# A change to a kernel

A Trainium2 kernel in raw Bass. Each change is traced through the code before it is run; then its result is given, and at the end why.

## The inputs

The reference program's inputs, by name, type and shape:

~~~text
L0_attn_x: float32 [1, 2048, 128]
L0_attn_q_w: float32 [128, 128]
L0_attn_k_w: float32 [128, 128]
L0_attn_v_w: float32 [128, 128]
L0_attn_o_w: float32 [128, 128]
L0_attn_o_b: float32 [128]
L0_attn_unity_scale: float32 []
L0_ffn_W_exp: float32 [128, 512]
L0_ffn_b_exp: float32 [512]
L0_ffn_up_weights: float32 [9, 256, 2, 2]
L0_ffn_up_bias: float32 [512]
L0_ffn_down_weights: float32 [9, 256, 2, 2]
L0_ffn_W_con: float32 [512, 128]
L0_ffn_b_con: float32 [128]
L0_ffn_down_bias: float32 [128]
~~~

## The kernel

This version passes the check below. Parts that the changes do not touch are left out, as marked.

~~~python
from contextlib import ExitStack
import numpy as np
import concourse.bass as bass
from concourse import mybir
F32 = mybir.dt.float32
I32 = mybir.dt.int32
BF16 = mybir.dt.bfloat16
ACT = mybir.ActivationFunctionType
ALU = mybir.AluOpType
AX = mybir.AxisListType
P = 128
S = 2048
NT = S // P
QB = 512
NB = S // QB
TB = QB // P
HID = 512
NC = HID // P
STAGES = 9
NH = 16
D = 8
G = 4
NG = NH // G
STRIDE = 4
LOCAL = 8
KEYS = S // STRIDE
NCH = KEYS // P
PARTS = 3
PROD = PARTS * PARTS * D
ROWS = PROD + PARTS
UPN = NC * (2 ** STAGES // NC * 2 - 2)
DNN = 24 + 2 ** STAGES * 2 - 8
SLOT_LOADS = PARTS + 3
W = 64
WIN = 3 * (W + 2 * LOCAL) // 4
WSTEP = 3 * W // 4
PADK = 3 * LOCAL // 4
LK = 3 * S // 4 + 32
TK = 3 * P // 4
BW = (TB - 1) * TK + P
VC = 32
V1 = D + 1
VSW = 3 * V1
VLW = 2 * V1
XLW = 3 * S // 4 + 16
BIG = -1.0e30
EPS = 1e-5
SAFE = 40.0
SC = 2 * QB
NSTEP = 9
def program(nc, x, q_w, k_w, v_w, o_w, o_b, unity, w_exp_t, b_exp, up_near, up_far, up_b, dn_w, w_con, b_con, dn_b,
# ... lines 52 to 55 left out
    with ctx:
        def sb(name, shape, dt=F32):
            return ctx.enter_context(nc.sbuf_tensor(name, shape, dt))
        def sem(name):
            return ctx.enter_context(nc.semaphore(name))
        q_st = nc.dram_tensor("q_parts", [NB, PARTS, PARTS, P, QB], BF16, kind="Internal").ap()
        ks_st = nc.dram_tensor("k_strided_parts", [NCH, PARTS, P, P], BF16, kind="Internal").ap()
        kl_st = nc.dram_tensor("k_local_parts", [PARTS, P, LK], BF16, kind="Internal").ap()
        m_st = nc.dram_tensor("neg_max_by_query", [PARTS, NB, NH * TB, P], BF16, kind="Internal").ap()
        X = sb("resid", [P, NT, P])
        XN = sb("xnorm", [P, 2, TB, P])
        XT = sb("xnorm_t", [P, QB])
        GH = sb("gelu_h", [P, NC, QB])
        UPW = sb("up_folded", [P, HID])
        WT = sb("w_exp_t_sb", [P, NC, P])
        WUP = sb("up_near_sb", [P, UPN])
        WUF = sb("up_far_sb", [P, HID])
        WDN = sb("down_stages_sb", [P, DNN])
        DNW = sb("down_folded", [P, NC, P])
        WCON = sb("w_con_sb", [P, NC, P])
        ARENA = sb("probs_all", [P, 10 * SC])
        BEX = sb("b_exp_sb", [P, NC])
        UBC = sb("up_bias_sb", [P, NC])
        BUP = sb("bias_up", [P, NC])
        ONE = sb("ones", [P, P])
        YB = sb("ffn_bias", [P, 2, P])
        OBB = sb("o_bias", [P, P])
        STAT = sb("stats", [P, NT, 6])
        MV = sb("mean_var", [P, NT, 2])
        VE = sb("var_eps", [P, NT])
        RS = sb("rstd", [P, NT])
        ID = sb("ident_sb", [P, P])
        IDB = sb("identb_sb", [P, P], BF16)
        MK = sb("mask_k_sb", [P, TB + 2, W])
        MQ = sb("mask_q_sb", [P, NT, WIN], BF16)
        QW = sb("q_w_sb", [P, P])
        KW = sb("k_w_sb", [P, P])
        VW = sb("v_w_sb", [P, P])
        OW = sb("o_w_sb", [P, P])
        UN = sb("unity_sb", [P, 1])
        SG = sb("sigm", [P, 4])
        QK = [ARENA[:, o:o + 2 * QB] for o in (0, 2 * QB)]
        QKR = ARENA[:, 4 * QB:6 * QB]
        QKP = [ARENA[:, o:o + 3 * QB].bitcast(BF16).rearrange("p (i s) -> p i s", i=PARTS) for o in (6 * QB, 9 * QB)]
        SOF, LOF = QB, QB + P
        VS = sb("v_strided", [P, NCH, NH * VSW + VC - VLW])
        VL = sb("v_local", [P, NT, NH * VLW + VC - VLW])
        ZB = sb("zerosb", [P, LK - PADK - 3 * S // 4], BF16)
        XN2 = sb("xnorm2", [P, TB, P])
        XT2 = sb("xnorm2_t", [P, QB])
        XTS = sb("xnorm2_t_strided", [P, NB, P])
        XTL = sb("xnorm2_t_local", [P, XLW])
        RSN = sb("rstd_tmp", [P, NT])
        SQ = sb("squares", [P, 2 * QB], BF16)
        HS = sb("head_sel_sb", [P, 32], BF16)
        NM = sb("norms", [64, NB])
        NX = sb("norms_max", [64, 1])
        FLT = sb("bound_row", [1, 64])
        FLP = sb("bound_products", [1, NH + 1])
        FLAG = sb("bounded", [1, 1], mybir.dt.int32)
        KS = sb("k_strided", [ROWS, NCH, NH, P], BF16)
        QS = sb("q_slots", [ROWS, NG, G, QB], BF16)
        KL = sb("k_local", [ROWS, NG, G, BW], BF16)
        PE_ = ARENA[:, 0:8 * SC].rearrange("p (a h c q) -> p a h c q", a=2, h=G, c=2)
        PL = ARENA[:, 8 * SC:9 * SC].rearrange("p (h t q) -> p h t q", h=G, t=TB)
        OS = sb("o_sb", [P, QB // 2])
        RD = sb("rden", [P, 2, G, 2])
        CT = sb("ctx_rows", [P, TB, P])
        CTT = sb("ctx_t", [P, QB])
        MXS = sb("max_strided", [P, NH, TB])
        MXL = sb("max_local", [P, NH, TB])
        MX = sb("neg_max", [P, NH, TB])
        MT = sb("neg_max_t", [NH * TB, P])
        MR = sb("neg_max_rest", [NH * TB, P])
        MP = sb("neg_max_parts", [NH * TB, PARTS, P], BF16)
        PS = ctx.enter_context(nc.psum_tensor("ps", [P, 8, 512], F32))
# ... lines 132 to 170 left out
        ks_out = [sem(f"ks_out{b}") for b in range(NB)]
        kl_out = [sem(f"kl_out{b}") for b in range(NB)]
        q_out = [sem(f"q_out{b}") for b in range(NB)]
        pl_ready = sem("pl_ready")
        sig = sem("sig")
        ld_ks = [sem(f"ld_ks{b}") for b in range(NB)]
        ld_mq = sem("ld_mq")
        sq_done = sem("sq_done")
        nm_ps = sem("nm_ps")
        nm_step = sem("nm_step")
        bt_ps = sem("bt_ps")
        flag_set = sem("flag_set")
        mx_ps = sem("mx_ps")
        mx_red = sem("mx_red")
        mx_step = sem("mx_step")
        mt_ps = sem("mt_ps")
        mt_step = sem("mt_step")
        mx_out = sem("mx_out")
        ld_q = [sem(f"ld_q{g}") for g in range(NG)]
        s_ps = sem("s_ps")
        p_ready = sem("p_ready")
        pv_half = sem("pv_half")
        o_ps = sem("o_ps")
        o_sb = sem("o_sb")
        ot_ps = sem("ot_ps")
        o_den = sem("o_den")
        o_ctx = sem("o_ctx")
        ct_ps = sem("ct_ps")
        ct_sb = sem("ct_sb")
        op_ps = sem("op_ps")
        x2_done = sem("x2_done")
        one_set = sem("one_set")
        qtr_part = sem("qtr_part")
        qtr_ready = sem("qtr_ready")
        xtl_zero = sem("xtl_zero")
        bup_set = sem("bup_set")
        obias_added = sem("obias_added")
        def levels(n, at):
            out, size = [], n
            while size <= NC * HID:
                out.append(ARENA[:, at:at + size])
                at += size
                size *= 2
            return out
        UPB = [WUP[:, 0:2 * NC]] + levels(4 * NC, 0)
        def pairs_of(b):
            return range(max(0, TB * b - 1), TB * b + TB - (b < NB - 1))
        DNB = [WDN[:, 0:2 * NC]] + levels(4 * NC, 2 * NC * HID)
        block = ctx.enter_context(nc.Block())
        @block.sync
        def _(sp):
# ... lines 222 to 237 left out
            sp.dma_start(m_st, zeros_q).then_inc(pads_out, 16)
            sp.dma_start(KS[PROD:ROWS, :, :, :], ones_s).then_inc(pads_out, 16)
            sp.wait_ge(zero_set, 1)
            for a, n in ((0, PADK), (PADK + 3 * S // 4, LK - PADK - 3 * S // 4)):
                sp.dma_start(kl_st[:, :, a:a + n].rearrange("j p k -> p j k"),
                             ZB[:, None, 0:n].to_broadcast([P, PARTS, n])).then_inc(pads_out, 16)
            sp.wait_ge(pads_out, 16 * 4)
            def load_strided(b):
                sp.wait_ge(ks_out[b], 16)
                for i in range(PARTS):
                    sp.dma_start(KS[i * PARTS * D:(i + 1) * PARTS * D, b, :, :].rearrange("r h k -> r (h k)"),
                                 ks_st[b].rearrange("j (d h) k -> (j d) (h k)", h=NH)).then_inc(ld_ks[b], 16)
            def load_q(it, g, done):
                src = q_st[it].rearrange("i j (d h) s -> (i j d) h s", h=NH)[:, G * g:G * (g + 1), :]
                sp.dma_start(QS[0:PROD, g, :, :], src).then_inc(done, 16)
            def load_k(it, g, done):
                keys = kl_st.rearrange("j (d h) s -> (j d) h s", h=NH)[:, G * g:G * (g + 1), it * 3 * P:it * 3 * P + BW]
                for i in range(PARTS):
                    sp.dma_start(KL[i * PARTS * D:(i + 1) * PARTS * D, g, :, :], keys).then_inc(done, 16)
            def load_max(it, g, done):
                sp.dma_start(QS[PROD:ROWS, g, :, :],
                             m_st[:, it, G * g * TB:(G * g + G) * TB, :].rearrange("i (h t) c -> i h (t c)", h=G)
                             ).then_inc(done, 16)
            def load_ones(it, g):
                hs = slice(G * g, G * g + G)
                sp.dma_start(KL[PROD:ROWS, g, :, :], ones_l[:, hs, it * 3 * P:it * 3 * P + BW]).then_inc(ld_q[g], 16)
            for b in range(NB):
                sp.wait_ge(split, 4 * b + 4)
                sp.dma_start(ks_st[b].rearrange("j p k -> p j k"), QKP[b % 2][:, :, SOF:LOF]).then_inc(ks_out[b], 16)
                sp.dma_start(kl_st[:, :, PADK + 3 * P * b:PADK + 3 * P * (b + 1)].rearrange("j p k -> p j k"),
                             QKP[b % 2][:, :, LOF:2 * QB]).then_inc(kl_out[b], 16)
                for j in range(PARTS):
                    sp.dma_start(q_st[b, :, j].rearrange("i p s -> p i s"), QKP[b % 2][:, :, 0:QB]).then_inc(q_out[b], 16)
                if b == 0:
                    for g in range(NG):
                        load_max(0, g, ld_q[g])
                        load_ones(0, g)
                if b == 1:
                    load_strided(0)
                    sp.wait_ge(q_out[0], 16 * PARTS)
                    for g in range(NG):
                        load_q(0, g, ld_q[g])
# ... lines 280 to 290 left out
            with sp.If(sp.value_load(FLAG[0:1, 0:1], min_val=0, max_val=1) == 0):
# ... lines 292 to 295 left out
                for b in range(NB):
                    sp.wait_ge(q_out[b], 16 * PARTS)
                for it in range(NB):
                    if it:
# ... lines 300 to 314 left out
            for b in range(NB):
                sp.wait_ge(q_out[b], 16 * PARTS)
            for it in range(1, NB):
                for g in range(NG):
# ... lines 319 to 328 left out
        def _(pool):
            pool.memset(ZB[:, :], 0.0).then_inc(zero_set, 1)
            pool.memset(XTL[:, 0:PADK], 0.0).then_inc(xtl_zero, 1)
            pool.memset(XTL[:, PADK + 3 * S // 4:XLW], 0.0).then_inc(xtl_zero, 1)
            pool.memset(VS[:, :, :], 0.0).then_inc(v_zero, 1)
            pool.memset(VL[:, :, :], 0.0).then_inc(v_zero, 1)
            pool.wait_ge(v_zero, 2)
            pool.memset(VS[:, :, 0:NH * VSW].rearrange("p c (h k) -> p c h k", h=NH)[:, :, :, V1 + D:V1 + D + 1], 1.0).then_inc(v_ones, 1)
            for r in range(2):
                pool.wait_ge(v_ones, r + 1)
# ... lines 339 to 346 left out
        def _(pe):
            def transpose_block(b):
                pe.wait_ge(xn_ready, b + 1)
                if b:
                    pe.wait_ge(xt_ready, b)
                for t in range(TB):
                    mm = pe.transpose(PS[:, 0, t * P:(t + 1) * P], XN[:, b % 2, t, :], ID[:, :])
                mm.then_inc(xt_ps, 1)
            def ffn_up(b, chunks=range(NC)):
                pe.wait_ge(xt_ready, b + 1)
                if 2 <= b < NB:
                    pe.wait_ge(qk_ready, 3 * (b - 1))
                    pe.wait_ge(v_ready, 3 * (b - 1))
                for c in chunks:
                    if b % NB:
                        pe.wait_ge(g_ready, NC * (b - 1) + c + 1)
                    pe.matmul(PS[:, 1 + c, :], UPW[:, c * P:(c + 1) * P], XT[:, :], start=True, stop=True).then_inc(h_ps, 1)
            pe.wait_ge(one_set, 1)
            pe.wait_ge(ld_uf, 16 * NC)
# ... lines 366 to 390 left out
            def ffn_down(b):
                if b == 0:
                    pe.wait_ge(dnw_sb, 1)
                pe.wait_ge(g_ready, NC * (b + 1))
                if b % NB:
                    pe.wait_ge(y_done, b)
                for t in range(TB):
                    for c in range(NC):
                        mm = pe.matmul(PS[:, 5, t * P:(t + 1) * P], GH[:, c, t * P:(t + 1) * P], DNW[:, c, :],
                                       start=(c == 0), stop=(c == NC - 1))
                mm.then_inc(y_ps, 1)
            def turn_rows(b):
                pe.wait_ge(qx_ready, b + 1)
                if b:
                    pe.wait_ge(qtr_ready, b)
                for t in range(TB):
                    natural = PS[:, 6, :].rearrange("p (a t r q) -> p a r t q", a=2, t=2, r=2)[:, t // 2, t % 2]
                    mm = pe.transpose(natural, XN2[:, t, :], ID[:, :])
                mm.then_inc(qt_ps, 1)
            def qkv(b):
                pe.wait_ge(qt_ready, b + 1)
                if b:
                    pe.wait_ge(qk_ready, 3 * b)
                    pe.wait_ge(v_ready, 3 * b)
                pe.matmul(PS[:, 1, :], QW[:, :], XT2[:, :], start=True, stop=True).then_inc(qkv_ps, 1)
                pe.wait_ge(qtr_part, b + 1)
                pe.matmul(PS[:, 2, 0:P], KW[:, :], XTS[:, b, :], start=True, stop=True)
                pe.wait_ge(qtr_ready, b + 1)
                pe.matmul(PS[:, 2, P:QB], KW[:, :], XTL[:, PADK + 3 * P * b:PADK + 3 * P * (b + 1)], start=True, stop=True).then_inc(qkv_ps, 1)
                pe.wait_ge(xtl_zero, 2)
                pe.wait_ge(g_ready, NC * min(b + 2, NB))
                mm = pe.matmul(PS[:, 3, 0:P], XTS[:, b, :], VW[:, :], start=True, stop=True)
                for n, t in enumerate(pairs_of(b), 1):
                    for r in range(2):
                        mm = pe.matmul(PS[r * W:(r + 1) * W, 3 + n // TB, n % TB * P:(n % TB + 1) * P],
                                       XTL[:, (2 * t + r) * WSTEP:(2 * t + r) * WSTEP + W], VW[:, :], start=True, stop=True)
                mm.then_inc(qkv_ps, 1)
            def norm_sums(b):
                pe.wait_ge(sq_done, b + 1)
                if b:
                    pe.wait_ge(nm_step, b)
                for c in range(2):
                    mm = pe.matmul(PS[32 * c:32 * c + 32, 7, :], HS[:, :], SQ[:, QB * c:QB * (c + 1)], start=True, stop=True,
                                   skip_group_check=True)
                mm.then_inc(nm_ps, 1)
            for b in range(NB + 1):
# ... lines 437 to 451 left out
            pe.wait_ge(nm_step, NB + 1)
            pe.transpose(PS[0:1, 7, 0:64], NX[:, :], ID[0:64, 0:64]).then_inc(bt_ps, 1)
            pe.wait_ge(qk_ready, 3 * NB)
            pe.wait_ge(v_ready, 3 * NB)
            pe.wait_ge(flag_set, 1)
            with pe.If(pe.value_load(FLAG[0:1, 0:1], min_val=0, max_val=1) == 0):
                for b in range(NB):
                    pe.wait_ge(ld_ks[b], 16 * PARTS)
                for it in range(NB):
                    pe.wait_ge(ld_mq, 16 * (PARTS + 1) * NG * (it + 1))
                    for t in range(TB):
                        for j in range(NG + 1):
                            n = 5 * TB * it + 5 * t + j
                            if n >= 2:
                                pe.wait_ge(mx_red, n - 1)
                            if n == 20 * it and it:
                                pe.wait_ge(mt_step, 5 * it)
                            half = 4 * (n % 2)
                            if j < NG:
                                for h in range(G):
                                    mm = pe.matmul(PS[:, half + h, :], QS[0:PROD, j, h, t * P:(t + 1) * P],
                                                   KS[0:PROD, :, G * j + h, :], start=True, stop=True)
                            else:
                                for c in range(2):
                                    pe.matmul(PS[:, half + c, 0:8 * WIN], IDB[:, :],
                                              MQ[:, TB * it + t:TB * it + t + 1, :].to_broadcast([P, 8, WIN]),
                                              start=True, stop=False, skip_group_check=True)
                                    for h in range(8):
                                        hh = 8 * c + h
                                        for w in range(2):
                                            q0 = t * P + w * W
                                            k0 = (2 * t + w) * WSTEP
                                            mm = pe.matmul(PS[w * W:(w + 1) * W, half + c, h * WIN:(h + 1) * WIN],
                                                           QS[0:PROD, hh // G, hh % G, q0:q0 + W],
                                                           KL[0:PROD, hh // G, hh % G, k0:k0 + WIN],
                                                           start=False, stop=(h == 7), skip_group_check=True)
                            mm.then_inc(mx_ps, 1)
                    pe.wait_ge(mx_step, 2 * (it + 1))
                    pe.transpose(PS[0:NH * TB, 0, 0:P], MX[:, :, :].rearrange("p h t -> p (h t)"), ID[:, :]).then_inc(mt_ps, 1)
                pe.wait_ge(mt_step, 5 * NB)
                pe.wait_ge(mx_red, 5 * TB * NB)
                pe.wait_ge(ld_mq, 16 * ((PARTS + 1) * NG * NB + (PARTS + 2) * NG))
            pe.end_ifs()
            def scores(it, g, s):
                k = NSTEP * g + s
                if it or k >= 3:
                    pe.wait_ge(p_ready, NSTEP * NG * it + k - 2 if k >= 3 else NSTEP * NG * it)
                b0 = 2 * (k % 3)
                if s < 8:
                    pair, h = s // G, s % G
                    for c in range(2):
                        ch = 2 * pair + c
                        mm = pe.matmul(PS[:, b0 + c, :], KS[:, ch, G * g + h, :], QS[:, g, h, :],
                                       start=True, stop=True)
                else:
                    for h in range(G):
                        for t in range(TB):
                            for r in range(2):
                                w = 2 * t + r
                                mm = pe.matmul(PS[r * W:(r + 1) * W, b0 + h // 2, (h % 2 * TB + t) * W:(h % 2 * TB + t + 1) * W],
                                               KL[:, g, h, w * WSTEP:w * WSTEP + W], QS[:, g, h, w * W:(w + 1) * W], start=True, stop=True)
                mm.then_inc(s_ps, 1)
            def values(it, g, pair, c):
                n = NG * it + g
                if pair == 0 and c == 0:
                    pe.wait_ge(p_ready, NSTEP * n + 4)
                    if n:
                        pe.wait_ge(o_sb, n)
                if pair == 1 and c == 0:
                    pe.wait_ge(p_ready, NSTEP * n + 8)
                for r in range(2):
                    for h in range(G):
                        at = VSW * (G * g + h) + V1 * (1 - r)
                        probs = PE_[:, pair, h, c, :].rearrange("p (t r q) -> p r t q", t=TB, r=2)[:, r]
                        mm = pe.matmul(PS[VC * h:VC * (h + 1), 6, 0:QB // 2], VS[:, 2 * pair + c, at:at + VC], probs,
                                       start=(pair == 0 and c == 0 and r == 0), stop=False, skip_group_check=True)
                if c == 1:
                    mm.then_inc(pv_half, 1)
            def values_local(it, g):
                n = NG * it + g
                pe.wait_ge(pl_ready, n + 1)
                for t in range(TB):
                    for h in range(G):
                        at = VLW * (G * g + h)
                        mm = pe.matmul(PS[VC * h:VC * (h + 1), 6, t * W:(t + 1) * W], VL[:, TB * it + t, at:at + VC],
                                       PL[:, h, t, :], start=False, stop=True, skip_group_check=True)
                mm.then_inc(o_ps, 1)
            def turn(it, g):
                n = NG * it + g
                pe.wait_ge(o_sb, n + 1)
                if n:
                    pe.wait_ge(o_ctx, 2 * n)
                if g == 0 and it:
                    pe.wait_ge(x2_done, it)
                for t in range(2):
                    mm = pe.transpose(PS[:, 7, t * P:(t + 1) * P], OS[:, t * P:(t + 1) * P], ID[:, :])
                mm.then_inc(ot_ps, 1)
            def ctx_turn(it):
                pe.wait_ge(o_ctx, 2 * NG * (it + 1))
                for t in range(TB):
                    mm = pe.transpose(PS[:, 7, t * P:(t + 1) * P], CT[:, t, :], ID[:, :])
                mm.then_inc(ct_ps, 1)
            def project(it):
                pe.wait_ge(ct_sb, it + 1)
                for t in range(TB):
                    mm = pe.matmul(PS[:, 7, t * P:(t + 1) * P], CTT[:, t * P:(t + 1) * P], OW[:, :], start=True, stop=True)
                mm.then_inc(op_ps, 1)
            for it in range(NB):
                for g in range(NG):
                    before = (it, g - 1) if g else (it - 1, NG - 1) if it else None
                    pe.wait_ge(ld_q[g], 16 * SLOT_LOADS * (it + 1))
                    for s in range(NSTEP):
                        if it == 0 and g == 0 and s in (0, G):
                            for c in range(2):
                                pe.wait_ge(ld_ks[2 * (s // G) + c], 16 * PARTS)
                        scores(it, g, s)
                        if before and s == 2:
                            values(*before, 1, 0)
                            values(*before, 1, 1)
                        if before and s == 4:
                            values_local(*before)
                        if s == 6:
                            values(it, g, 0, 0)
                        if before and s == (7 if g else 5):
                            turn(*before)
                        if s == 7 and it and g == 0:
                            ctx_turn(it - 1)
                        if s == 7:
                            values(it, g, 0, 1)
                        if s == 8 and it and g == 0:
                            project(it - 1)
            values(NB - 1, NG - 1, 1, 0)
            values(NB - 1, NG - 1, 1, 1)
            values_local(NB - 1, NG - 1)
            transpose_block(NB)
            turn(NB - 1, NG - 1)
            ffn_up(NB)
            ctx_turn(NB - 1)
            project(NB - 1)
            for b in range(NB, 2 * NB):
                if b > NB:
                    ffn_up(b)
                if b < 2 * NB - 1:
                    transpose_block(b + 1)
                ffn_down(b)
        @block.scalar
        def _(act):
            for r in range(NC):
                act.dma_start(WUF[32 * r:32 * r + 1, :], up_far[r:r + 1, :]).then_inc(ld_uf, 16)
            act.dma_start(WT[:, :, :], w_exp_t.rearrange("(c p) d -> p c d", p=P)).then_inc(ld_wt, 16)
            act.dma_start(UN[:, :], unity[None, :].partition_broadcast(P).rearrange("p a b -> p (a b)")).then_inc(ld_un, 16)
            act.dma_start(BEX[:, :], b_exp).then_inc(ld_un, 16)
            act.dma_start(UBC[:, :], up_b).then_inc(ld_un, 16)
            act.dma_start(ID[:, :], ident).then_inc(ld_id, 16)
            act.wait_ge(ld_un, 16 * 3)
            act.activation(SG[:, 0:1], UN[:, :], ACT.Exp, scale=-1.0).then_inc(sig, 1)
            def operand(b):
                act.wait_ge(xt_ps, b + 1)
                if b:
                    act.wait_ge(h_ps, NC * b)
                act.activation(XT[:, :], PS[:, 0, :], ACT.Copy).then_inc(xt_ready, 1)
            def gelu(b):
                for c in range(NC):
                    act.wait_ge(h_ps, NC * b + c + 1)
                    if b and c == 0:
                        act.wait_ge(y_ps, b)
                    if b == 0 and c == 0:
                        act.wait_ge(bup_set, 1)
                    act.activation(GH[:, c, :], PS[:, 1 + c, :], ACT.Gelu, bias=BUP[:, c:c + 1]).then_inc(g_ready, 1)
            def qkv(b):
                q, sk, lk = QK[b % 2][:, 0:QB], QK[b % 2][:, SOF:LOF], QK[b % 2][:, LOF:2 * QB]
                act.wait_ge(qt_ps, b + 1)
                if b:
# ... lines 625 to 636 left out
                act.activation(sk, PS[:, 2, 0:P], ACT.Copy).then_inc(qk_ready, 1)
                act.activation(lk, PS[:, 2, P:QB], ACT.Copy).then_inc(qk_ready, 1)
                act.wait_ge(qkv_ps, 3 * b + 3)
                vps = PS[:, 3:5, :].rearrange("p a b -> p (a b)")
                n = len(pairs_of(b))
                act.activation(VS[:, b, 0:NH * VSW].rearrange("p (h k) -> p h k", h=NH)[:, :, V1:V1 + D],
                               vps[:, 0:P].rearrange("p (h d) -> p h d", d=D), ACT.Copy).then_inc(v_ready, 1)
                for r in range(2):
                    rows, ts = slice(r * W, (r + 1) * W), slice(pairs_of(b)[0], pairs_of(b)[0] + n)
                    act.activation(VL[rows, ts, 0:NH * VLW].rearrange("p t (h k) -> p t h k", h=NH)[:, :, :, r * V1:r * V1 + D],
                                   vps[rows, P:(n + 1) * P].rearrange("p (t h d) -> p t h d", t=n, d=D), ACT.Copy).then_inc(v_ready, 1)
            act.wait_ge(sig, 3)
# ... lines 649 to 659 left out
                    operand(b + 1)
                if b == 1:
                    act.wait_ge(v_ones, 3)
                if b >= 1:
                    qkv(b - 1)
            act.wait_ge(sig, 4)
            act.activation(SG[:, 3:4], SG[:, 0:1], ACT.Exp).then_inc(sig, 1)
            for b in range(NB):
                act.wait_ge(ks_out[b], 16)
            for b in range(NB):
                act.wait_ge(kl_out[b], 16)
            for b in range(NB):
                act.wait_ge(q_out[b], 16 * PARTS)
            for it in range(NB):
                for g in range(NG):
                    u = NG * it + g
                    for s in range(NSTEP):
                        k = NSTEP * g + s
                        act.wait_ge(s_ps, NSTEP * u + s + 1)
                        b0 = 2 * (k % 3)
                        if s < 8:
                            pair, h = s // G, s % G
                            if u and h == 0:
                                act.wait_ge(pv_half, 2 * (u - 1) + pair + 1)
                            act.activation(PE_[:, pair, h, :, :], PS[:, b0:b0 + 2, :], ACT.Exp).then_inc(p_ready, 1)
                        else:
                            if u:
                                act.wait_ge(o_ps, u)
                            act.activation(PL[:, :, :, :].rearrange("p h t q -> p (h t q)"),
                                           PS[:, b0:b0 + 2, :].rearrange("p a b -> p (a b)"), ACT.Exp).then_inc(p_ready, 1)
            act.wait_ge(sig, 5)
            act.activation(SG[:, 3:4], SG[:, 0:1], ACT.Gelu).then_inc(sig, 1)
            operand(NB)
            for b in range(NB, 2 * NB):
                gelu(b)
                if b < 2 * NB - 1:
                    operand(b + 1)
        @block.vector
        def _(dve):
            lnc = [0]
            def ln_link(ins):
                lnc[0] += 1
                ins.then_inc(ln_step, 1)
            def ln_next(ins):
                ln_link(ins)
                dve.wait_ge(ln_step, lnc[0])
            def moments(a, n):
                for t in range(a, a + n):
                    ln_link(dve.bn_stats(STAT[:, t, :], X[:, t, :]))
                dve.wait_ge(ln_step, lnc[0])
                for t in range(a, a + n):
                    ln_link(dve.bn_aggr(MV[:, t, :], STAT[:, t, :]))
                dve.wait_ge(ln_step, lnc[0])
            def rstd(a, n):
                v, y, z = VE[:, a:a + n], RS[:, a:a + n], RSN[:, a:a + n]
                ln_next(dve.tensor_scalar(v, MV[:, a:a + n, 1], EPS, None, ALU.add))
                ln_next(dve.tensor_scalar(z.bitcast(I32), v.bitcast(I32), 1, None, ALU.logical_shift_right))
                ln_next(dve.tensor_scalar(y.bitcast(I32), z.bitcast(I32), -1.0, float(0x5F3759DF), ALU.mult, ALU.add))
                for _ in range(3):
                    ln_next(dve.scalar_tensor_tensor(z, y, -0.5, y, ALU.mult, ALU.mult))
                    ln_next(dve.tensor_tensor(z, z, v, ALU.mult))
                    ln_next(dve.scalar_tensor_tensor(y, z, 1.5, y, ALU.add, ALU.mult))
            def layernorm(a, n):
                moments(a, n)
                rstd(a, n)
            def normalize(b, xn, done):
                if done is xn_ready:
                    xn = xn[:, b % 2]
                for t in range(TB):
                    i = (b % NB) * TB + t
                    ins = dve.tensor_scalar(xn[:, t, :], X[:, i, :], MV[:, i, 0:1], RS[:, i:i + 1], ALU.subtract, ALU.mult)
                ins.then_inc(done, 1)
            def add_bias(b):
                ts = slice((b % NB) * TB, (b % NB) * TB + TB)
                dve.wait_ge(xn_ready, b + 1)
                bias = YB[:, 0:1, :].to_broadcast([P, TB, P])
                dve.scalar_tensor_tensor(X[:, ts, :], bias, 0.5, X[:, ts, :], ALU.mult, ALU.add).then_inc(r_ready, 1)
# ... lines 737 to 742 left out
            def widen(new, old, w, m, done):
                v = new.rearrange("p (m h s) -> p m h s", m=m, h=2)
                o = old.rearrange("p (m s) -> p m s", m=m)[:, :, None, :].to_broadcast(list(v.shape))
                dve.tensor_tensor(v, o, w, ALU.mult).then_inc(done, 1)
            dve.wait_ge(ld_up, 16)
            at = 2 * NC
            for st in range(1, STAGES - 2):
                n = NC * 2 ** (st + 1)
                w = WUP[:, at:at + n].rearrange("p (m h s) -> p m h s", m=NC, h=2)
                widen(UPB[st], UPB[st - 1], w, NC, up_fold)
                dve.wait_ge(up_fold, st)
                at += n
            dve.wait_ge(wbc, 1)
            widen(UPB[STAGES - 2], UPB[STAGES - 3], PS[:, 6:8, :].rearrange("p a (m h s) -> p (a m) h s", m=2, h=2), NC, up_fold)
# ... lines 757 to 762 left out
            normalize(0, XN, xn_ready)
            def lengthen(st, w, at, n):
                new, old = DNB[st], DNB[st - 1]
                m = n // 2
                o = old.rearrange("p (c m) -> p c m", c=NC)[:, :, :, None].to_broadcast([P, NC, m, 2])
                dve.tensor_tensor(new.rearrange("p (c m h) -> p c m h", c=NC, h=2), o, w, ALU.mult).then_inc(dn_fold, 1)
                dve.wait_ge(dn_fold, st)
            dve.wait_ge(ld_dn, 16)
            lengthen(1, WDN[:, 2 * NC:6 * NC].rearrange("p (c m h) -> p c m h", c=NC, h=2), 2 * NC, 4)
            at = 6 * NC
            for st in range(2, STAGES):
                n = 2 ** (st + 1)
                w = WDN[:, at:at + n].rearrange("p (m h) -> p m h", h=2)[:, None, :, :].to_broadcast([P, NC, n // 2, 2])
                lengthen(st, w, at, n)
                at += n
            dve.wait_ge(bup_ps, 1)
            dve.tensor_tensor(BUP[:, :], PS[:, 7, 0:NC], UBC[:, :], ALU.add).then_inc(bup_set, 1)
# ... lines 780 to 785 left out
            def ffn_ahead(b):
                dve.wait_ge(xt_ps, b)
                normalize(b + 1, XN, xn_ready)
            def ffn_sum(b):
                add_bias(b)
                dve.wait_ge(r_ready, b + 2)
                dve.wait_ge(y_ps, b + 1)
                ts = slice((b % NB) * TB, (b % NB) * TB + TB)
                dve.scalar_tensor_tensor(X[:, ts, :], PS[:, 5, :].rearrange("p (t d) -> p t d", t=TB), 0.5, X[:, ts, :],
                                         ALU.mult, ALU.add).then_inc(y_done, 1)
            def split_block(b):
                dve.wait_ge(qk_ready, 3 * b + 3)
                if b >= 2:
                    dve.wait_ge(ks_out[b - 2], 16)
                    dve.wait_ge(kl_out[b - 2], 16)
                    dve.wait_ge(q_out[b - 2], 16 * PARTS)
                x, p = QK[b % 2], QKP[b % 2]
                dve.tensor_copy(p[:, 0, :], x).then_inc(split, 1)
# ... lines 804 to 809 left out
            def norms(b):
                dve.wait_ge(nm_ps, b + 1)
                dve.tensor_reduce(NM[:, b:b + 1], PS[0:64, 7, :], AX.X, ALU.max).then_inc(nm_step, 1)
# ... lines 813 to 839 left out
            with dve.If(dve.value_load(FLAG[0:1, 0:1], min_val=0, max_val=1) == 0):
                for it in range(NB):
                    for t in range(TB):
                        for j in range(NG + 1):
# ... lines 844 to 846 left out
                            if j < NG:
                                dve.tensor_reduce(MXS[:, G * j:G * j + G, t], PS[:, half:half + 4, :], AX.X, ALU.max).then_inc(mx_red, 1)
                            else:
                                dve.tensor_reduce(MXL[:, :, t].rearrange("p (c h) -> p c h", c=2),
                                                  PS[:, half:half + 2, 0:8 * WIN].rearrange("p c (h k) -> p c h k", h=8),
# ... lines 852 to 854 left out
                    dve.wait_ge(mx_step, 2 * it + 1)
                    dve.tensor_scalar(MX[:, :, :], MX[:, :, :], -1.0, None, ALU.mult).then_inc(mx_step, 1)
                    dve.wait_ge(mt_ps, it + 1)
                    dve.tensor_copy(MT[:, :], PS[0:NH * TB, 0, 0:P]).then_inc(mt_step, 1)
                    dve.wait_ge(mt_step, 5 * it + 1)
                    if it:
                        dve.wait_ge(mx_out, 16 * it)
                    dve.tensor_copy(MP[:, 0, :], MT[:, :]).then_inc(mt_step, 1)
                    dve.wait_ge(mt_step, 5 * it + 2)
                    dve.tensor_tensor(MR[:, :], MT[:, :], MP[:, 0, :], ALU.subtract).then_inc(mt_step, 1)
                    dve.wait_ge(mt_step, 5 * it + 3)
                    dve.tensor_copy(MP[:, 1, :], MR[:, :]).then_inc(mt_step, 1)
                    dve.wait_ge(mt_step, 5 * it + 4)
                    dve.tensor_tensor(MP[:, 2, :], MR[:, :], MP[:, 1, :], ALU.subtract).then_inc(mt_step, 1)
            dve.end_ifs()
            dve.wait_ge(qx_ready, NB)
            def finish_unit(it, g):
                n = NG * it + g
                dve.wait_ge(o_ps, n + 1)
                if n:
                    dve.wait_ge(ot_ps, n)
                dve.tensor_copy(OS[:, :], PS[:, 6, 0:QB // 2]).then_inc(o_sb, 1)
                dve.wait_ge(ot_ps, n + 1)
                ov = PS[:, 7, 0:QB // 2].rearrange("p (t h c) -> p t h c", t=2, h=G)
                dve.reciprocal(RD[:, :, :, :], ov[:, :, :, D:D + V1 + 1:V1]).then_inc(o_den, 1)
                dve.wait_ge(o_den, n + 1)
                if g == 0 and it:
                    dve.wait_ge(ct_ps, it)
                for r in range(2):
                    dve.tensor_tensor(CT[:, r:TB:2, G * D * g:G * D * (g + 1)].rearrange("p t (h d) -> p t h d", h=G),
                                      ov[:, :, :, r * V1:r * V1 + D], RD[:, :, :, r:r + 1].to_broadcast([P, 2, G, D]),
                                      ALU.mult).then_inc(o_ctx, 1)
            def finish_block(it):
                ts = slice(it * TB, it * TB + TB)
                dve.tensor_tensor(X[:, ts, :], X[:, ts, :], OBB[:, None, :].to_broadcast([P, TB, P]), ALU.add).then_inc(obias_added, 1)
                dve.wait_ge(ct_ps, it + 1)
                dve.tensor_copy(CTT[:, :], PS[:, 7, :]).then_inc(ct_sb, 1)
                dve.wait_ge(obias_added, it + 1)
                dve.wait_ge(op_ps, it + 1)
                dve.tensor_tensor(X[:, ts, :], PS[:, 7, :].rearrange("p (t d) -> p t d", t=TB), X[:, ts, :],
                                  ALU.add).then_inc(x2_done, 1)
            def mask_local(it, g):
                n = NG * it + g
                dve.wait_ge(p_ready, NSTEP * n + 9)
                edge = 0 if it == 0 else 2 if it == NB - 1 else 1
                band = MK[:, edge:edge + TB, :].rearrange("p t q -> p (t q)")[:, None, :].to_broadcast([P, G, TB * W])
                pl = PL[:, :, :, :].rearrange("p h t q -> p h (t q)")
                dve.scalar_tensor_tensor(pl, pl, 3.0e38, band, ALU.min, ALU.mult).then_inc(pl_ready, 1)
            for it in range(NB):
                for g in range(NG):
# ... lines 905 to 909 left out
                    mask_local(it, g)
                    if it and g == 0:
                        dve.wait_ge(x2_done, it)
                        moments((it - 1) * TB, TB)
                    if it and g == 1:
                        rstd((it - 1) * TB, TB)
                    if it == 1 and g == 2:
                        normalize(NB, XN, xn_ready)
                    if it == 2 and g == 2:
                        ffn_ahead(NB)
            finish_unit(NB - 1, NG - 1)
            finish_block(NB - 1)
            dve.wait_ge(x2_done, NB)
            layernorm((NB - 1) * TB, TB)
            ffn_sum(NB)
# ... lines 925 to 928 left out
def constants():
# ... lines 930 to 936 left out
    for t in range(TB + 2):
        for w in range(2):
            key = (0 if t == 0 else NT - 1 if t == TB + 1 else 1) * P + w * W + np.concatenate([rel, np.zeros(W - WIN)])
            mask_k[w, :, t, :] = inside & ((key >= 0) & (key < S))[:, None]
    mq = np.zeros((P, NT, WIN), np.float32)
    for t in range(NT):
        for w in range(2):
            key = t * P + w * W + rel
            shut = far | (key < 0)[:, None] | (key >= S)[:, None]
            mq[w * W:(w + 1) * W, t, :] = np.where(shut, BIG, 0.0).T
    ones_l = np.ones((PARTS, NH, LK), np.float32)
    ones_l[:, :, :PADK] = 0.0
    ones_l[:, :, PADK + 3 * S // 4:] = 0.0
    return {
        "ident": np.eye(P, dtype=np.float32), "identb": np.eye(P).astype(bf),
        "mask_k": mask_k.reshape(P, TB + 2, W), "mask_q": mq.astype(bf), "head_sel": np.tile(np.eye(NH, 32), (D, 1)).astype(bf),
        "ones_s": np.ones((PARTS, NCH, NH, P)).astype(bf), "ones_l": ones_l.astype(bf),
        "zeros_q": np.zeros((PARTS, NB, NH * TB, P)).astype(bf),
    }
def up_layout(w):
    w = w.reshape(STAGES, HID // 2, 2, 2)
    p, c, h = (np.arange(n).reshape(sh) for n, sh in ((P, (P, 1, 1, 1)), (NC, (1, NC, 1, 1)), (2, (1, 1, 2, 1))))
    near = []
    for st in range(STAGES - 2):
        s = np.arange(2 ** st)
        pair = (c * 2 ** (6 - st) + (p >> (st + 1))) * 2 ** st + s
        near.append(w[st][pair, h, (p >> st) & 1].reshape(P, -1))
    c, s = np.arange(NC)[:, None, None], np.arange(P)
    seven = w[STAGES - 2][(c >> 1) * P + s, h[0], c & 1]
    eight = w[STAGES - 1].transpose(2, 1, 0)
    return np.concatenate(near, 1), np.concatenate([seven.reshape(2, HID), eight.reshape(2, HID)])
def down_layout(w):
    w = w.reshape(STAGES, HID // 2, 2, 2)
    p, c, h = np.arange(P)[:, None, None], np.arange(NC)[:, None], np.arange(2)
    out = [w[STAGES - 1][(c & 1) * P + p, c >> 1, h].reshape(P, -1)]
    c4, h8 = np.arange(NC)[:, None, None], np.arange(2)[:, None]
    out.append(w[STAGES - 2][h8 * P + p[..., None], c4 & 1, h].reshape(P, -1))
    for st in range(STAGES - 3, -1, -1):
        hi = np.arange(2 ** (8 - st))[:, None]
        out.append(w[st][hi * 2 ** st + (p & (2 ** st - 1)), (p >> st) & 1, h].reshape(P, -1))
    return np.concatenate(out, 1)
_INS = ["L0_attn_x", "L0_attn_q_w", "L0_attn_k_w", "L0_attn_v_w", "L0_attn_o_w", "L0_attn_o_b", "L0_attn_unity_scale",
        "L0_ffn_W_exp", "L0_ffn_b_exp", "L0_ffn_up_weights", "L0_ffn_up_far", "L0_ffn_up_bias", "L0_ffn_down_weights", "L0_ffn_W_con",
        "L0_ffn_b_con", "L0_ffn_down_bias"]
def kernel(**inputs):
    import concourse.bacc as bacc
    from concourse.bass_utils import run_bass_kernel_spmd as run
    nc = bacc.Bacc("TRN2", target_bir_lowering=False, num_devices=1)
    arrays, args = {}, []
    laid = {k: np.asarray(v) for k, v in inputs.items()}
# ... lines 987 to 998 left out
    for name, a in arrays.items():
        args.append(nc.dram_tensor(name, a.shape, mybir.dt.from_np(a.dtype), kind="ExternalInput").ap())
    args.append(nc.dram_tensor("out", (1, S, P), F32, kind="ExternalOutput").ap())
# ... lines 1002 to 1005 left out
~~~

## The check

Each version is built for the chip and then run in the instruction-level simulator with its race detector on. The run must end, and the outputs must be finite and agree with the reference within bounds. A version can fail by a data race, a semaphore race, a deadlock, NaN or inf, wrong values, a read of memory that it has not written, or a refusal by the build. The simulator fills memory that was never written with NaN and refuses most reads of bytes that still belong to an earlier tile.

## Change 1, to the kernel above

~~~diff
--- before.py
+++ after.py
@@ -189,7 +189,7 @@
         ld_q = [sem(f"ld_q{g}") for g in range(NG)]
         s_ps = sem("s_ps")
         p_ready = sem("p_ready")
-        pv_half = sem("pv_half")
+        pv_done = sem("pv_done")
         o_ps = sem("o_ps")
         o_sb = sem("o_sb")
         ot_ps = sem("ot_ps")
@@ -498,10 +498,10 @@
                     pe.wait_ge(p_ready, NSTEP * NG * it + k - 2 if k >= 3 else NSTEP * NG * it)
                 b0 = 2 * (k % 3)
                 if s < 8:
-                    pair, h = s // G, s % G
-                    for c in range(2):
-                        ch = 2 * pair + c
-                        mm = pe.matmul(PS[:, b0 + c, :], KS[:, ch, G * g + h, :], QS[:, g, h, :],
+                    ch, m = s // 2, s % 2
+                    for i in range(2):
+                        h = 2 * m + i
+                        mm = pe.matmul(PS[:, b0 + i, :], KS[:, ch, G * g + h, :], QS[:, g, h, :],
                                        start=True, stop=True)
                 else:
                     for h in range(G):
@@ -511,40 +511,34 @@
                                 mm = pe.matmul(PS[r * W:(r + 1) * W, b0 + h // 2, (h % 2 * TB + t) * W:(h % 2 * TB + t + 1) * W],
                                                KL[:, g, h, w * WSTEP:w * WSTEP + W], QS[:, g, h, w * W:(w + 1) * W], start=True, stop=True)
                 mm.then_inc(s_ps, 1)
-            def values(it, g, pair, c):
+            def values(it, g, ch):
                 n = NG * it + g
-                if pair == 0 and c == 0:
-                    pe.wait_ge(p_ready, NSTEP * n + 4)
-                    if n:
-                        pe.wait_ge(o_sb, n)
-                if pair == 1 and c == 0:
-                    pe.wait_ge(p_ready, NSTEP * n + 8)
+                pe.wait_ge(p_ready, NSTEP * n + 2 * ch + 2)
+                if ch == 0 and n >= 2:
+                    pe.wait_ge(o_ctx, 2 * (n - 1))
+                if ch == 0 and it and g == 1:
+                    pe.wait_ge(x2_done, it)
                 for r in range(2):
                     for h in range(G):
                         at = VSW * (G * g + h) + V1 * (1 - r)
-                        probs = PE_[:, pair, h, c, :].rearrange("p (t r q) -> p r t q", t=TB, r=2)[:, r]
-                        mm = pe.matmul(PS[VC * h:VC * (h + 1), 6, 0:QB // 2], VS[:, 2 * pair + c, at:at + VC], probs,
-                                       start=(pair == 0 and c == 0 and r == 0), stop=False, skip_group_check=True)
-                if c == 1:
-                    mm.then_inc(pv_half, 1)
+                        probs = PE_[:, ch // 2, h, ch % 2, :].rearrange("p (t r q) -> p r t q", t=TB, r=2)[:, r]
+                        mm = pe.matmul(PS[VC * h:VC * (h + 1), 6 + n % 2, 0:QB // 2], VS[:, ch, at:at + VC], probs,
+                                       start=(ch == 0 and r == 0), stop=False, skip_group_check=True)
+                mm.then_inc(pv_done, 1)
             def values_local(it, g):
                 n = NG * it + g
                 pe.wait_ge(pl_ready, n + 1)
                 for t in range(TB):
                     for h in range(G):
                         at = VLW * (G * g + h)
-                        mm = pe.matmul(PS[VC * h:VC * (h + 1), 6, t * W:(t + 1) * W], VL[:, TB * it + t, at:at + VC],
+                        mm = pe.matmul(PS[VC * h:VC * (h + 1), 6 + n % 2, t * W:(t + 1) * W], VL[:, TB * it + t, at:at + VC],
                                        PL[:, h, t, :], start=False, stop=True, skip_group_check=True)
                 mm.then_inc(o_ps, 1)
             def turn(it, g):
                 n = NG * it + g
                 pe.wait_ge(o_sb, n + 1)
-                if n:
-                    pe.wait_ge(o_ctx, 2 * n)
-                if g == 0 and it:
-                    pe.wait_ge(x2_done, it)
                 for t in range(2):
-                    mm = pe.transpose(PS[:, 7, t * P:(t + 1) * P], OS[:, t * P:(t + 1) * P], ID[:, :])
+                    mm = pe.transpose(PS[:, 6 + n % 2, QB // 2 + t * P:QB // 2 + (t + 1) * P], OS[:, t * P:(t + 1) * P], ID[:, :])
                 mm.then_inc(ot_ps, 1)
             def ctx_turn(it):
                 pe.wait_ge(o_ctx, 2 * NG * (it + 1))
@@ -561,27 +555,22 @@
                     before = (it, g - 1) if g else (it - 1, NG - 1) if it else None
                     pe.wait_ge(ld_q[g], 16 * SLOT_LOADS * (it + 1))
                     for s in range(NSTEP):
-                        if it == 0 and g == 0 and s in (0, G):
-                            for c in range(2):
-                                pe.wait_ge(ld_ks[2 * (s // G) + c], 16 * PARTS)
+                        if it == 0 and g == 0 and s < 8 and s % 2 == 0:
+                            pe.wait_ge(ld_ks[s // 2], 16 * PARTS)
                         scores(it, g, s)
-                        if before and s == 2:
-                            values(*before, 1, 0)
-                            values(*before, 1, 1)
-                        if before and s == 4:
+                        if before and s == 1:
+                            values(*before, 3)
+                        if before and s == 3:
                             values_local(*before)
-                        if s == 6:
-                            values(it, g, 0, 0)
-                        if before and s == (7 if g else 5):
+                        if s in (3, 5, 7):
+                            values(it, g, s // 2 - 1)
+                        if before and s == (8 if g else 5):
                             turn(*before)
                         if s == 7 and it and g == 0:
                             ctx_turn(it - 1)
-                        if s == 7:
-                            values(it, g, 0, 1)
                         if s == 8 and it and g == 0:
                             project(it - 1)
-            values(NB - 1, NG - 1, 1, 0)
-            values(NB - 1, NG - 1, 1, 1)
+            values(NB - 1, NG - 1, 3)
             values_local(NB - 1, NG - 1)
             transpose_block(NB)
             turn(NB - 1, NG - 1)
@@ -678,10 +667,10 @@
                         act.wait_ge(s_ps, NSTEP * u + s + 1)
                         b0 = 2 * (k % 3)
                         if s < 8:
-                            pair, h = s // G, s % G
-                            if u and h == 0:
-                                act.wait_ge(pv_half, 2 * (u - 1) + pair + 1)
-                            act.activation(PE_[:, pair, h, :, :], PS[:, b0:b0 + 2, :], ACT.Exp).then_inc(p_ready, 1)
+                            ch, m = s // 2, s % 2
+                            if u and m == 0:
+                                act.wait_ge(pv_done, 4 * (u - 1) + ch + 1)
+                            act.activation(PE_[:, ch // 2, 2 * m:2 * m + 2, ch % 2, :], PS[:, b0:b0 + 2, :], ACT.Exp).then_inc(p_ready, 1)
                         else:
                             if u:
                                 act.wait_ge(o_ps, u)
@@ -873,9 +862,9 @@
                 dve.wait_ge(o_ps, n + 1)
                 if n:
                     dve.wait_ge(ot_ps, n)
-                dve.tensor_copy(OS[:, :], PS[:, 6, 0:QB // 2]).then_inc(o_sb, 1)
+                dve.tensor_copy(OS[:, :], PS[:, 6 + n % 2, 0:QB // 2]).then_inc(o_sb, 1)
                 dve.wait_ge(ot_ps, n + 1)
-                ov = PS[:, 7, 0:QB // 2].rearrange("p (t h c) -> p t h c", t=2, h=G)
+                ov = PS[:, 6 + n % 2, QB // 2:QB].rearrange("p (t h c) -> p t h c", t=2, h=G)
                 dve.reciprocal(RD[:, :, :, :], ov[:, :, :, D:D + V1 + 1:V1]).then_inc(o_den, 1)
                 dve.wait_ge(o_den, n + 1)
                 if g == 0 and it:
~~~

### Trace

1. Hunks in order.
- `pv_half` is renamed `pv_done`.
- `scores`: step `s < 8` takes chunk `s // 2`, heads `2m`, `2m+1`, banks `b0`, `b0+1`.
- `values(it, g, ch)`: new waits on `p_ready`, `o_ctx`, `x2_done`; the `o_sb` wait goes; output in bank `6 + n % 2`, columns 0:256; one `pv_done` increment per call.
- `values_local`: bank `6 + n % 2`.
- `turn`: the `o_ctx` and `x2_done` waits go; output in bank `6 + n % 2`, columns 256:512.
- PE loop: `ld_ks` waits at even steps; `values(*before, 3)` at s=1, `values_local` at s=3, chunks 0..2 at s=3, 5, 7, `turn` at s=8 (s=5 for g=0). `ctx_turn` (s=7) and `project` (s=8) still write all of bank 7.
- Tail: one `values(3, 3, 3)`.
- ScalarE: `pv_done` wait and new `PE_` slice.
- `finish_unit`: reads both halves of bank `6 + n % 2`.

2. Do the indices agree? `PE_` is `[p, a, h, c, q]` with q = 512. Step s=5 has ch=2, m=1 and writes `PE_[:, 1, 2:4, 0, :]`, shape [128, 2, 512], from the banks holding heads 2 and 3. `values` with ch=2 reads `PE_[:, 1, h, 0, :]` against `VS[:, 2, ...]`. They agree. In `scores`, `KS[:, ch]` is first read at s = 2ch, after `pe.wait_ge(ld_ks[s // 2], 16 * PARTS)`. Each output stays within one bank, in fp32.

3. Are the probabilities ready, and free before rewriting? Chunk ch needs activations 2ch and 2ch+1, count `9n + 2ch + 2`, which is the wait: n=0 gives 2, 4, 6, 8; n=15, ch=3 gives 143. Each is issued after `scores` of that step. PE issues chunks 0, 1, 2, 3 of a unit before chunk 0 of the next, so `pv_done` is `4n + ch + 1` after chunk ch. The ScalarE wait `4 * (u - 1) + ch + 1` names the previous reader of the same slice. For u=1, s=6 it is 4, met by `values(*before, 3)` at s=1. For s=0 it is 1, met in unit 0. No cycle arises here.

4. Bank reuse between units n-2 and n. `values(n, 0)` waits for `o_ctx >= 2(n-1)`: for n=2 that is 2, both multiplies of unit 0, which come after its `OS` copy through `ot_ps` and `o_den`. This covers unit n-2's copy; the removed `o_sb` wait also covered unit n-1's, which now reads the other bank. It also covers unit n-2's reads for `turn(n)`, which follows `values(n, 0)` on PE (the removed `o_ctx` wait covered unit n-1's reads too, which are now of the other bank); the Trainium skill, "PSUM — Partial Sum Buffer", states that matmuls start and complete in program order. `turn(n-2)` is issued at s=8 or s=5 of unit n-1, before the wait at s=3 of unit n.

5. Does `turn` disturb an accumulation? It waits for `o_sb >= n + 1`, so the copy of columns 0:256 is finished, and the next group in that bank opens with `start=True` at `ch == 0 and r == 0` for each of the four quadrants. Cleared bits meet no open group.

6. Bank 7 against `ctx_turn` and `project` inside the loop. For g=0, n = 4·it is even, so the running unit uses bank 6. At n=4: unit 3 (bank 7) gets chunk 3 at s=1, local at s=3, `turn` at s=5. `ctx_turn(0)` at s=7 waits for `o_ctx >= 8`, all of unit 3's reads. `project(0)` waits for `ct_sb >= 1`, the copy `CTT <- PS[:, 7, :]`. Unit 5 opens bank 7 after `pe.wait_ge(x2_done, it)` under `g == 1`, so the residual add has read it. Units 7, 11 and 15 rely on step 4 alone, with no `project` in between.

7. Can VectorE meet these waits? Lines 905 to 909, which place `finish_unit` and `finish_block`, are left out. From the printed tail, `finish_unit(3, 3)` follows the loop, and `mask_local(it, g)` is followed by `dve.wait_ge(x2_done, it)` at g=0. `mask_local(n)` needs `p_ready >= 9n + 9`, hence `scores` at s=8 of unit n. `turn(n-1)` at s=8 comes after that `scores` and needs only `o_sb >= n`, which needs `o_ps >= n` from s=3. `finish_unit(n-1)` then blocks on `ot_ps`, passes, and `mask_local(n)` follows, in time for `values_local(n)` at s=3 of unit n+1. `values(n+1, 0)` needs `o_ctx >= 2n`: correction to step 4's reading, `2 * ((n+1) - 1) = 2n` counts units 0..n-1, so it is `finish_unit(n-1)`, available as just shown. `values_local(*before)` precedes it at the same step without a cycle.

8. A VectorE read of one bank beside PE writes of the other. `finish_unit(n-1)` reads bank `6 + (n-1) % 2` while unit n writes the other bank. The next writer of the bank being read is unit n+1, held by step 4. `OS` is rewritten only after `dve.wait_ge(ot_ps, n)`.

9. First use: unit 1 writes bank 7 at its s=3 with `n >= 2` false and `it` zero. The earlier readers of bank 7 are `norms` and the bound transpose; PE has passed `pe.wait_ge(flag_set, 1)`, and in the max branch `pe.wait_ge(mx_red, 5 * TB * NB)`. The flag code is left out; unit 1 additionally sits behind `p_ready >= 11`. The printed lines show no fault there.

10. Tail. `values(3, 3, 3)` and `values_local(3, 3)` finish bank 7. `transpose_block(NB)` writes bank 0; the last score step k=35 uses banks 4, 5, k=33 uses 0, 1, and `pl_ready >= 16` implies `p_ready >= 144`, so all Exp reads are done. `turn(3, 3)` waits for `o_sb >= 16`, `ctx_turn(3)` for `o_ctx >= 32`. The removed `x2_done` wait applied only at g=0, whose `turn` now writes bank 6.

11. Score banks. The wait in `scores` is unchanged: k=3 waits for `9·NG·it + 1`, the reader of banks 0, 1. Nine steps per unit keep `k % 3` in phase. The `QS`/`KL` reload waits are left out; `scores` positions and `s_ps` counts are unchanged.

12. `CT` and the moved `turn`. For g=0 the call is `turn(it-1, 3)` at s=5, before `ctx_turn` at s=7, which needs its result: in order. `finish_unit(it, 0)` still waits for `ct_ps >= it` before writing `CT`. `turn(it, 0)` comes at s=8 of g=1, after `project`.

13. Weighing. Indices, counts and start flags agree, and no cycle appears in the printed order. The riskiest new access is unit 5's `start=True` matmul into bank 7 after `project(0)`, closed by `pe.wait_ge(x2_done, it)`, with `pe.wait_ge(o_ctx, 2 * (n - 1))` closing ordinary reuse. The residual doubt is the left-out VectorE placement and the build's handling of the strided Exp output. The version is expected to pass.

Verdict before the run: it passes the check (chance of passing: 82 in 100).

### Result

The version passed the check. It also gave the right result on a Trainium2 chip.

## Why change 1 passed

A near version failed with a data race:

~~~text
PsumBankConflict: PSUM bank conflict (core 0): DVE READ(ps) and the earlier PE WRITE(ps) both use PSUM bank 6, partitions 0-31, and nothing orders them: the earlier instruction is PE instruction #318 and engine DVE is only synchronized with PE instructions through #313.
Prior Instruction I-1734 :  PE Matmult out=[dt.float32@ps_set+3328:[[4096, 32], [1, 256]]] in=[dt.float32@probs_all_set+64:[[10240, 128], [128, 4], [1, 64]], dt.float32@v_strided_set+108:[[1784, 128], [1, 32]]] start_tensor_calc=False stop_tensor_calc=False tile_size=(128, 32) tile_position=(0, 0) 
[cut]
~~~

From that version to this one:

~~~diff
--- before.py
+++ after.py
@@ -512,16 +512,16 @@
                                                KL[:, g, h, w * WSTEP:w * WSTEP + W], QS[:, g, h, w * W:(w + 1) * W], start=True, stop=True)
                 mm.then_inc(s_ps, 1)
-            def out_cols(n):
-                return QB // 2 * (n % 2)
             def values(it, g, ch):
                 n = NG * it + g
                 pe.wait_ge(p_ready, NSTEP * n + 2 * ch + 2)
                 if ch == 0 and n >= 2:
-                    pe.wait_ge(o_sb, n - 1)
+                    pe.wait_ge(o_ctx, 2 * (n - 1))
+                if ch == 0 and it and g == 1:
+                    pe.wait_ge(x2_done, it)
                 for r in range(2):
                     for h in range(G):
                         at = VSW * (G * g + h) + V1 * (1 - r)
                         probs = PE_[:, ch // 2, h, ch % 2, :].rearrange("p (t r q) -> p r t q", t=TB, r=2)[:, r]
-                        mm = pe.matmul(PS[VC * h:VC * (h + 1), 6, out_cols(n):out_cols(n) + QB // 2], VS[:, ch, at:at + VC], probs,
+                        mm = pe.matmul(PS[VC * h:VC * (h + 1), 6 + n % 2, 0:QB // 2], VS[:, ch, at:at + VC], probs,
                                        start=(ch == 0 and r == 0), stop=False, skip_group_check=True)
                 mm.then_inc(pv_done, 1)
@@ -532,5 +532,5 @@
                     for h in range(G):
                         at = VLW * (G * g + h)
-                        mm = pe.matmul(PS[VC * h:VC * (h + 1), 6, out_cols(n) + t * W:out_cols(n) + (t + 1) * W], VL[:, TB * it + t, at:at + VC],
+                        mm = pe.matmul(PS[VC * h:VC * (h + 1), 6 + n % 2, t * W:(t + 1) * W], VL[:, TB * it + t, at:at + VC],
                                        PL[:, h, t, :], start=False, stop=True, skip_group_check=True)
                 mm.then_inc(o_ps, 1)
@@ -538,10 +538,6 @@
                 n = NG * it + g
                 pe.wait_ge(o_sb, n + 1)
-                if n:
-                    pe.wait_ge(o_ctx, 2 * n)
-                if g == 0 and it:
-                    pe.wait_ge(x2_done, it)
                 for t in range(2):
-                    mm = pe.transpose(PS[:, 7, t * P:(t + 1) * P], OS[:, t * P:(t + 1) * P], ID[:, :])
+                    mm = pe.transpose(PS[:, 6 + n % 2, QB // 2 + t * P:QB // 2 + (t + 1) * P], OS[:, t * P:(t + 1) * P], ID[:, :])
                 mm.then_inc(ot_ps, 1)
             def ctx_turn(it):
@@ -867,7 +863,7 @@
                 if n:
                     dve.wait_ge(ot_ps, n)
-                dve.tensor_copy(OS[:, :], PS[:, 6, QB // 2 * (n % 2):QB // 2 * (n % 2) + QB // 2]).then_inc(o_sb, 1)
+                dve.tensor_copy(OS[:, :], PS[:, 6 + n % 2, 0:QB // 2]).then_inc(o_sb, 1)
                 dve.wait_ge(ot_ps, n + 1)
-                ov = PS[:, 7, 0:QB // 2].rearrange("p (t h c) -> p t h c", t=2, h=G)
+                ov = PS[:, 6 + n % 2, QB // 2:QB].rearrange("p (t h c) -> p t h c", t=2, h=G)
                 dve.reciprocal(RD[:, :, :, :], ov[:, :, :, D:D + V1 + 1:V1]).then_inc(o_den, 1)
                 dve.wait_ge(o_den, n + 1)
~~~

The riskiest place is the overlap the change creates: `values(it, g, 0)` of unit n+1 now follows `values_local(*before)` at s=3, so TensorE writes the next sum while VectorE copies unit n into `OS`. The index `6 + n % 2` keeps it right, since writer and reader use different banks.

The near version kept both units in bank 6 and split them by `out_cols(n)`. Its `pe.wait_ge(o_sb, n - 1)` covers only unit n-2's copy. The message names a DVE read of bank 6, partitions 0-31, unordered with PE instruction #318 (I-1734), a `values` matmul. Its `v_strided_set+108` is `VSW * 4`, so g=1, h=0, r=1, chunk 0, five instructions after #313. Its output `ps_set+3328` is `6 * 512 + 256`, columns 256:512. In that version the only printed VectorE read of bank 6 in the attention loop is the `OS` copy, here the preceding unit's copy of columns 0:256. The rule comes from the Trainium skill, "PSUM — Partial Sum Buffer", and the message agrees: two engines on one bank and quadrant collide even at disjoint columns. The original kernel was protected by `pe.wait_ge(o_sb, n)`.

With `turn` writing columns 256:512 of the unit's own bank, `pe.wait_ge(o_ctx, 2 * (n - 1))` before reuse covers all reads of unit n-2. `pe.wait_ge(x2_done, it)` at `g == 1` keeps bank 7 from units 5, 9 and 13 until `project`'s result is read. No run shown here has the two-bank layout without these two waits.

The trace in hindsight. Step 8 decided it: VectorE reads one bank while TensorE writes the other, and step 4's `o_ctx` wait holds the next writer. Step 6 closed bank 7. Three steps slip without changing the verdict. Step 7 calls its count a correction to step 4, but step 4 was right: `2n` for unit n+1 is the same wait as `2(n-1)` for unit n. Step 8 names unit n+1 as the next writer of the bank being read, but `turn(n-1)` writes that bank between the reads, behind `o_sb`, and after units 3, 7 and 11 the next writers of bank 7 are `ctx_turn` and `project`, which step 6 covers. Step 9 lists the bound transpose as a reader of bank 7, although it writes the bank, and it omits the earlier reads by `widen` and the `BUP` add. Steps 7, 9 and 11 rested on left-out lines: the placement of `finish_unit` and `finish_block`, the flag code, and the `QS`/`KL` reload waits. The result settles these, and the build accepted the strided Exp output doubted in step 13.

To carry over. When a change double-buffers a PSUM accumulator so that TensorE writes one unit while VectorE reads the previous one, check that the two use different banks or quadrants, not merely different columns. Then check that the first matmul into a reused bank waits for every earlier reader of that bank.
